# A change to a kernel

A Trainium2 kernel in raw Bass. Each change is traced through the code before it is run; then its result is given, and at the end why.

## The inputs

From the reference program:

~~~python
kernel_name = 'mk_adj_preln_d4_adj_r2_f3cd3f'
~~~

The reference program's inputs, by name, type and shape:

~~~text
x: float32 [2048, 512]
adj: float32 [2048, 2048]
L0_gnn_W_seq: float32 [512, 512]
L0_gnn_a1: float32 [32]
L0_gnn_a2: float32 [32]
L0_gnn_W_out: float32 [512, 512]
L0_gnn_b_out: float32 [512]
L1_gnn_W1: float32 [512, 64]
L1_gnn_W2: float32 [64, 64]
L1_gnn_W3: float32 [512, 64]
L1_gnn_U1_0: float32 [512, 512]
L1_gnn_U1_1: float32 [512, 512]
L1_gnn_U2_0: float32 [512, 512]
L1_gnn_U2_1: float32 [512, 512]
L1_gnn_gamma: float32 [512]
L1_gnn_beta: float32 [512]
L2_gnn_W: float32 [8, 512, 64]
L2_gnn_a1: float32 [8, 64]
L2_gnn_a2: float32 [8, 64]
L2_gnn_W1: float32 [256, 512]
L2_gnn_b1: float32 [256]
L2_gnn_W2: float32 [128, 256]
L2_gnn_b2: float32 [128]
L2_gnn_W3: float32 [256, 128]
L2_gnn_b3: float32 [256]
L2_gnn_W4: float32 [512, 256]
L2_gnn_b4: float32 [512]
L3_gnn_W_q: float32 [512, 512]
L3_gnn_b_q: float32 [512]
L3_gnn_W_k: float32 [512, 512]
L3_gnn_b_k: float32 [512]
L3_gnn_W_v: float32 [512, 512]
L3_gnn_b_v: float32 [512]
~~~

## The kernel

This version passes the check below. Parts that the changes do not touch are left out, as marked.

~~~python
from contextlib import ExitStack
import numpy as np
import concourse.bass as bass
from concourse import mybir
F32 = mybir.dt.float32
BF16 = mybir.dt.bfloat16
ALU = mybir.AluOpType
ACT = mybir.ActivationFunctionType
AX = mybir.AxisListType
N = 2048
D = 512
P = 128
NT = N // P
KC = D // P
PARTS = 3
EPS = 1e-5
class Link:
    def __init__(self, eng, sem, base=0):
        self.eng, self.sem, self.base, self.k = eng, sem, base, 0
    def __call__(self, ins):
        self.k += 1
        ins.then_inc(self.sem, 1)
        self.eng.wait_ge(self.sem, self.base + self.k)
# ... lines 24 to 33 left out
def cols(t, width):
    return bass.ds(t * width, width)
class Program:
# ... lines 37 to 50 left out
    def sb(self, name, shape, dt=F32):
        return self.ctx.enter_context(self.nc.sbuf_tensor(f"{name}_{self.n}", shape, dt))
    def ps(self, name, shape, dt=F32):
        return self.ctx.enter_context(self.nc.psum_tensor(f"{name}_{self.n}", shape, dt))
    def sem(self, name):
        sem = self.nc.alloc_semaphore(f"{name}_{self.n}")
        if not name.rstrip("01").endswith("stored"):
            self.sems.append(sem)
        return sem
    def passed(self, eng):
        eng.sem_inc(self.ticks, 1)
    def block(self):
        return self.ctx.enter_context(self.nc.Block())
# ... lines 64 to 67 left out
        block = pr.block()
# ... lines 69 to 79 left out
def transpose_adjacency(pr, c, adj, adjT_dram):
    nc = pr.nc
    adjT = c["adjT"]
    with pr.stage():
        raw = [pr.sb(f"raw{u}", [P, N]) for u in range(2)]
        cast = [pr.sb(f"cast{u}", [P, N], BF16) for u in range(2)]
        turned = [pr.ps(f"turned{u}", [P, NT, P], BF16) for u in range(2)]
        loaded = [pr.sem(f"loaded{u}") for u in range(2)]
        cast_done = pr.sem("cast_done")
        turn_done = pr.sem("turn_done")
        kept = pr.sem("kept")
        stored = pr.sem("stored")
        block = pr.block()
# ... lines 93 to 104 left out
        def _(dve):
            dve.sem_inc(cast_done, 2)
            with dve.Fori(0, NT // 2) as i:
                for u in range(2):
                    dve.wait_ge(loaded[u], 16 * i + 16)
                    dve.wait_ge(turn_done, 2 * i + u + 1)
                    nc.vector.tensor_copy(cast[u][:], raw[u][:]).then_inc(cast_done, 1)
# ... lines 112 to 122 left out
        def _(act):
            act.sem_inc(kept, 2)
            with act.Fori(0, NT // 2) as i:
                for u in range(2):
                    act.wait_ge(turn_done, 2 * i + u + 3)
                    nc.scalar.copy(adjT[:, :, cols(2 * i + u, P)], turned[u][:]).then_inc(kept, 1)
def reload_adjacency(pr, c, adjT_dram):
    with pr.stage():
        loaded = pr.sem("loaded")
        block = pr.block()
        @block.sync
# ... lines 134 to 139 stand in the diff
    x = [pr.sb(f"x{u}", [P, D]) for u in range(2)]
    h = [pr.sb(f"h{u}", [P, D]) for u in range(2)]
# ... lines 142 to 149 left out
    turn_done, hT_done = pr.sem("turn_done"), pr.sem("hT_done")
    order = pr.sem("order")
    def load(sp):
        for u in range(2):
            sp.dma_start(x[u][:], x_dram[cols(u, P), :]).then_inc(x_loaded[u], 16)
        with sp.Fori(1, NT // 2) as i:
            for u in range(2):
                sp.wait_ge(h_done, 2 * i + u + 1)
                sp.dma_start(x[u][:], x_dram[cols(2 * i + u, P), :]).then_inc(x_loaded[u], 16)
    def dve_step(dve, i, u, h_used, h_stored=None):
        link = Link(dve, order, (2 * i + u) * 4)
# ... lines 161 to 190 left out
def heads_project(pr, c, x_dram, w, a1, a2, seq_dram, scores, H, DH):
    nc = pr.nc
    with pr.stage():
        f = norm_and_turn(pr, c, x_dram)
        wsb = pr.sb("w", [P, KC, D])
        arow = pr.sb("arow", [P, 2, D])
        seq = [pr.sb(f"seq{u}", [P, D]) for u in range(2)]
        prod = [pr.sb(f"prod{v}", [P, H, DH]) for v in range(2)]
        proj = [pr.ps(f"proj{u}", [P, D]) for u in range(2)]
        w_loaded, a_loaded = pr.sem("w_loaded"), pr.sem("a_loaded")
        proj_done, seq_done, scored = pr.sem("proj_done"), pr.sem("seq_done"), pr.sem("scored")
        stored = [pr.sem(f"stored{u}") for u in range(2)]
        order = pr.sem("order_scores")
        block = pr.block()
        @block.sync
        def _(sp):
            sp.dma_start(wsb[:], w.rearrange("(k p) n -> p k n", p=P)).then_inc(w_loaded, 16)
            for v, a in enumerate((a1, a2)):
                sp.dma_start(arow[:, v, :], a.broadcast_to([P, D])).then_inc(a_loaded, 16)
            f["load"](sp)
        @block.gpsimd
        def _(pool):
            with pool.Fori(0, NT // 2) as i:
                for u in range(2):
                    pool.wait_ge(seq_done, 2 * i + u + 3)
                    pool.dma_start(seq_dram[cols(2 * i + u, P), :], seq[u][:]).then_inc(stored[u], 16)
            for u in range(2):
                pool.wait_ge(stored[u], 16 * (NT // 2))
# ... lines 219 to 241 left out
            pe.sem_inc(f["turn_done"], 2)
# ... lines 243 to 254 left out
        def _(act):
# ... lines 256 to 260 left out
            def copy_out(i, u):
                t = 2 * i + u
                act.wait_ge(proj_done, t + 3)
                act.wait_ge(scored, t + 1)
# ... lines 265 to 270 stand in the diff
        top = pr.sb("top", [P, H])
        top_all = pr.sb("top_all", [P, H])
# ... lines 273 to 275 left out
        order, top_done, all_done = pr.sem("order"), pr.sem("top_done"), pr.sem("all_done")
        turn_done, rows_done, stored = pr.sem("turn_done"), pr.sem("rows_done"), pr.sem("stored")
        a, b = scores[:, 0], scores[:, 1]
        wide = top_all[:].unsqueeze(1).broadcast_to([P, NT, H])
        block = pr.block()
        @block.vector
        def _(dve):
# ... lines 283 to 288 stand in the diff
            link(nc.vector.tensor_tensor(work[1][:], a, wide, ALU.add))
            link(nc.vector.tensor_scalar(work[2][:], work[1][:], 0.0, None, ALU.min))
            link(nc.vector.tensor_scalar(work[1][:], work[1][:], 0.0, None, ALU.max))
        @block.gpsimd
        def _(pool):
            pool.wait_ge(top_done, 1)
            nc.gpsimd.partition_all_reduce(top_all[:], top[:], P, bass.bass_isa.ReduceOp.max).then_inc(all_done, 1)
        @block.tensor
        def _(pe):
            for t in range(NT):
                ins = nc.tensor.transpose(turned[:, t, :], scores[:, 0, t, :], c["id32"][:])
            ins.then_inc(turn_done, 1)
# ... lines 301 to 310 left out
        def _(sp):
            sp.wait_ge(rows_done, 1)
            sp.dma_start(arow_dram[0:H, :], rows[:]).then_inc(stored, 16)
            sp.wait_ge(stored, 16)
def heads_attend(pr, c, fac, seq_dram, arow_dram, hid_dram, H, DH, g, HG):
    nc = pr.nc
    adjT = c["adjT"]
    W = DH + 1
    CG = HG * DH
    per = 512 // (2 * W)
    banks = -(-NT // per)
    h0 = g * HG
# ... lines 323 to 381 stand in the diff
            total = [t0, t1]
            total_done, T_done = pr.sem("total_done"), pr.sem("T_done")
            with nc.Block() as block:
# ... lines 385 to 397 left out
                def _(act):
                    act.sem_inc(T_done, 2)
                    with act.Fori(0, NT // 2) as i:
# ... lines 401 to 407 stand in the diff
        q = pr.sb("q", [P, NT, W])
# ... lines 409 to 465 stand in the diff
                    for m in range(NM):
                        j = NM * jq + m
                        pe.wait_ge(mask_done, h * NT + j + 1)
                        for t in range(NT):
                            for p in range(PARTS):
                                ins = nc.tensor.matmul(acc[t // per][:, t % per].rearrange("p v w -> p (v w)"),
                                                       M[m][:, t * P:(t + 1) * P],
                                                       R[:, bass.ds(j, 1), p, cols(h, 2 * W)].rearrange("p t w -> p (t w)"),
# ... lines 474 to 490 stand in the diff
            for buf, src, sem in sp_loads:
                eng.dma_start(buf[u][:], src(u)).then_inc(sem[u], 16)
        with eng.Fori(1, NT // 2) as i:
            for u in range(2):
                for s in freed:
                    eng.wait_ge(s, 2 * i + u + 1)
                for buf, src, sem in sp_loads:
                    eng.dma_start(buf[u][:], src(2 * i + u)).then_inc(sem[u], 16)
# ... lines 499 to 503 left out
        hid, x, y, low, e = ([pr.sb(f"{n}{u}", [P, D]) for u in range(2)] for n in ("hid", "x", "y", "low", "e"))
# ... lines 505 to 509 left out
        turn_done, hT_done, prod_done, low_done, e_done, out_done, order, order2 = (
            pr.sem(n) for n in ("turn_done", "hT_done", "prod_done", "low_done", "e_done", "out_done", "order", "order_sum"))
        block = pr.block()
        @block.sync
        def _(sp):
            sp.dma_start(wsb[:], w.rearrange("(k p) n -> p k n", p=P)).then_inc(w_loaded, 16)
            sp.dma_start(bsb[:], brow.broadcast_to([P, D])).then_inc(w_loaded, 16)
            tile_loads(pr, [(hid, lambda t: hid_dram[cols(t, P), :], hid_loaded),
                            (x, lambda t: x_dram[cols(t, P), :], x_loaded)])(sp, [out_done])
        @block.gpsimd
        def _(pool):
            with pool.Fori(0, NT // 2) as i:
                for u in range(2):
                    pool.wait_ge(out_done, 2 * i + u + 3)
                    pool.dma_start(out_dram[cols(2 * i + u, P), :], y[u][:]).then_inc(stored[u], 16)
            for u in range(2):
                pool.wait_ge(stored[u], 16 * (NT // 2))
# ... lines 527 to 584 left out
def features_keys(pr, c, x_dram, h_dram, w1, w2, w3, QW, K):
    nc = pr.nc
    with pr.stage():
        f = norm_and_turn(pr, c, x_dram)
        w1s, w3s, w2s = pr.sb("w1", [P, KC, 64]), pr.sb("w3", [P, KC, 64]), pr.sb("w2", [64, 64])
# ... lines 590 to 595 left out
        block = pr.block()
        @block.sync
        def _(sp):
            sp.dma_start(w1s[:], w1.rearrange("(k p) n -> p k n", p=P)).then_inc(w_loaded, 16)
            sp.dma_start(w3s[:], w3.rearrange("(k p) n -> p k n", p=P)).then_inc(w_loaded, 16)
            sp.dma_start(w2s[:], w2).then_inc(w_loaded, 16)
            f["load"](sp)
        @block.gpsimd
        def _(pool):
            with pool.Fori(0, NT // 2) as i:
                for u in range(2):
                    pool.wait_ge(f["h_done"], 2 * i + u + 3)
                    pool.dma_start(h_dram[cols(2 * i + u, P), :], f["h"][u][:]).then_inc(stored[u], 16)
            for u in range(2):
                pool.wait_ge(stored[u], 16 * (NT // 2))
        @block.vector
        def _(dve):
            dve.sem_inc(f["h_done"], 2)
            with dve.Fori(0, NT // 2) as i:
                for u in range(2):
                    f["dve_step"](dve, i, u, [f["turn_done"]], stored)
        @block.tensor
        def _(pe):
            pe.sem_inc(f["turn_done"], 2)
# ... lines 620 to 635 left out
        def _(act):
# ... lines 637 to 640 left out
            def copy_out(i, u):
                t = 2 * i + u
                act.wait_ge(kq_done, t + 3)
                nc.scalar.copy(qT[:], kq[:, 1, :]).then_inc(q_done, 1)
                nc.scalar.copy(K[:, cols(t, P)], kq[:, 0, :])
                act.wait_ge(qw_done, t + 1)
                nc.scalar.copy(QW[:, cols(t, P)], qw[:]).then_inc(copied, 1)
            one_ahead(act, front, copy_out)
def walk(pr, c, s, xf_dram, xf_new, z_dram, z_new, u1):
    nc = pr.nc
# ... lines 651 to 686 stand in the diff
        inv = [pr.sb(f"inv{u}", [P, 1]) for u in range(2)]
        acc = [pr.ps(f"acc{u}", [P, D]) for u in range(2)]
# ... lines 689 to 694 left out
        acc_done, new_done, turn_done, nT_done, prod_done, z_done, order = (
            pr.sem(n) for n in ("acc_done", "new_done", "turn_done", "nT_done", "prod_done", "z_done", "order_walk"))
        block = pr.block()
        @block.sync
        def _(sp):
            sp.dma_start(usb[:], u1.rearrange("(k p) n -> p k n", p=P)).then_inc(u_loaded, 16)
            tile_loads(pr, [(xf, lambda t: xf_dram[cols(t, P), :], xf_loaded),
                            (z, lambda t: z_dram[cols(t, P), :], z_loaded)])(sp, [new_done, z_done])
# ... lines 703 to 758 left out
        def _(dve):
            dve.sem_inc(new_done, 2)
            dve.sem_inc(z_done, 2)
            with dve.Fori(0, NT // 2) as i:
                for u in range(2):
# ... lines 764 to 772 left out
                    nc.vector.tensor_scalar(new[u][:], new[u][:], inv[u][:, 0:1], None, ALU.mult).then_inc(new_done, 1)
                    dve.wait_ge(prod_done, t + 3)
                    dve.wait_ge(z_loaded[u], 16 * i + 16)
# ... lines 776 to 785 stand in the diff
    with pr.stage():
# ... lines 787 to 791 left out
        usb = pr.sb("u2", [P, KC, D])
        w1s, w3s, w2s = pr.sb("w1", [P, KC, 64]), pr.sb("w3", [P, KC, 64]), pr.sb("w2", [64, 64])
# ... lines 794 to 796 left out
        mx, nmx, S, goal, lo, th, F, hit, kept, low_sum, unres, thr = (
            pr.sb(n, [P, G]) for n in ("mx", "nmx", "S", "goal", "lo", "th", "F", "hit", "kept", "low_sum", "unres", "thr"))
        inv = [pr.sb(f"inv{u}", [P, G]) for u in range(2)]
        top8, sum8a, sum8b, in8 = (pr.sb(n, [P, G, 8]) for n in ("top8", "sum8a", "sum8b", "in8"))
        flag, flagT = pr.sb("flag", [P, 32]), pr.sb("flagT", [P, 32])
        flag1, flag4 = pr.sb("flag1", [P, 1]), pr.sb("flag4", [1, 4])
        flagi = pr.sb("flagi", [1, 1], mybir.dt.int32)
# ... lines 804 to 807 left out
        o = pr.ps("o", [P, D])
# ... lines 809 to 818 stand in the diff
        def in_groups(eng, ahead, behind):
# ... lines 820 to 961 left out
        def _(dve):
            def halve(Ev, k, link):
                link(nc.vector.tensor_scalar(th[:], lo[:], ratio[:, bass.ds(k, 1)], None, ALU.mult))
                for u in range(G):
                    ins = nc.vector.scalar_tensor_tensor(out=junk[u], in0=Ev[:, u, :], scalar=th[:, u:u + 1],
                                                         in1=Ev[:, u, :], op0=ALU.is_ge, op1=ALU.mult,
                                                         accum_out=F[:, u:u + 1])
                link(ins)
# ... lines 970 to 977 stand in the diff
                                                        accum_out=low_sum[:, u:u + 1]))
                    pr.passed(dve)
# ... lines 980 to 989 left out
                link(nc.vector.tensor_copy(unres[:].unsqueeze(2), in8[:, :, 7:8]))
                link(nc.vector.tensor_scalar(in8[:, :, 0:7], in8[:, :, 0:7], -4.0, 4.0, ALU.mult, ALU.add))
# ... lines 992 to 999 stand in the diff
                for u in range(G):
                    t = G * g + u
                    dve.wait_ge(logits_kept, t + 1)
                    link(nc.vector.tensor_reduce(mx[:, u:u + 1], Ev[:, u, :], AX.X, ALU.max))
                    nc.vector.tensor_scalar(nmx[:, u:u + 1], mx[:, u:u + 1], -1.0, None, ALU.mult).then_inc(max_done, 1)
                dve.wait_ge(exp_done, G * (g + 1))
# ... lines 1006 to 1034 stand in the diff
                                                         in1=Ev[:, u, :], op0=ALU.is_ge, op1=ALU.mult,
                                                         accum_out=kept[:, u:u + 1]).then_inc(masked, 1)
                dve.wait_ge(masked, G * (g + 1))
                nc.vector.reciprocal(inv[v][:], kept[:]).then_inc(inv_done, 1)
                dve.wait_ge(inv_done, g + 1)
                link.k += 1
                dve.sem_inc(order, 1)
# ... lines 1042 to 1055 left out
        r_loaded, mv_done, std_done, out_done, order, order2 = (
            pr.sem(n) for n in ("r_loaded", "mv_done", "std_done", "out_done", "order", "order_stats"))
        block = pr.block()
        @block.sync
        def _(sp):
            sp.dma_start(rows[:, 0, :], gamma.broadcast_to([P, D])).then_inc(r_loaded, 16)
            sp.dma_start(rows[:, 1, :], beta.broadcast_to([P, D])).then_inc(r_loaded, 16)
            tile_loads(pr, [(z, lambda t: z_dram[cols(t, P), :], z_loaded),
                            (x, lambda t: x_dram[cols(t, P), :], x_loaded)])(sp, [out_done])
# ... lines 1065 to 1073 left out
        def _(act):
            with act.Fori(0, NT // 2) as i:
                for u in range(2):
                    act.wait_ge(mv_done, 2 * i + u + 1)
                    nc.scalar.activation(std[u][:], mv[u][:, 1:2], ACT.Sqrt, bias=c["eps"][:, 0:1]).then_inc(std_done, 1)
# ... lines 1079 to 1103 left out
        w1s, w2s, w3s, w4s = (pr.sb("w1", [P, KC, 256]), pr.sb("w2", [P, 2, 128]), pr.sb("w3", [P, 256]),
                              pr.sb("w4", [P, 2, D]))
        b1s, b2s, b3s, b4s = pr.sb("b1", [P, 2]), pr.sb("b2", [P, 1]), pr.sb("b3", [P, 2]), pr.sb("b4", [P, D])
        hid, x, low, e, y = ([pr.sb(f"{n}{u}", [P, D]) for u in range(2)] for n in ("hid", "x", "low", "e", "y"))
# ... lines 1108 to 1113 left out
        low_done, e_done, elu_done, turn_done, hT_done, out_done, order, order2 = (
            pr.sem(n) for n in ("low_done", "e_done", "elu_done", "turn_done", "hT_done", "out_done", "order", "order_sum"))
        l_done = [pr.sem(f"l{k}_done") for k in range(1, 5)]
        r_done = [pr.sem(f"r{k}_done") for k in range(1, 4)]
        block = pr.block()
# ... lines 1119 to 1218 left out
        block = pr.block()
# ... lines 1220 to 1246 left out
            pe.sem_inc(f["turn_done"], 2)
# ... lines 1248 to 1292 left out
        mx, nmx, S, inv = ([pr.sb(f"{n}{u}", [P, 1]) for u in range(2)] for n in ("mx", "nmx", "S", "inv"))
# ... lines 1294 to 1296 left out
        q_loaded, a_loaded, x_loaded, stored = ([pr.sem(f"{n}{u}") for u in range(2)]
                                                for n in ("q_loaded", "a_loaded", "x_loaded", "stored"))
        z_done, z_read, max_done, exp_done, turn_done, quad_done, pv_done, out_done, order, order2 = (
            pr.sem(n) for n in ("z_done", "z_read", "max_done", "exp_done", "turn_done", "quad_done", "pv_done",
                                "out_done", "order", "order_result"))
        block = pr.block()
        @block.sync
        def _(sp):
            tile_loads(pr, [(qT, lambda t: q_dram[cols(t, P), :].rearrange("p (k n) -> p k n", n=P), q_loaded),
                            (a, lambda t: adj[cols(t, P), :], a_loaded),
                            (x, lambda t: x_dram[cols(t, P), :], x_loaded)])(sp, [z_done, out_done])
# ... lines 1308 to 1405 left out
    ins = {"x": a["x"], "adj": a["adj"]}
# ... lines 1407 to 1429 left out
def build(nc, ins, out, stop=99):
    pr = Program(nc)
    root = ExitStack()
    with root:
        def sb(name, shape, dt=F32):
            return root.enter_context(nc.sbuf_tensor(name, shape, dt))
        def dram(name, shape=(N, D), dt=F32):
            return nc.dram_tensor(name, list(shape), dt, kind="Internal").ap()
        c = dict(id32=sb("id32", [P, P]), id16=sb("id16", [P, P], BF16), ones16=sb("ones16", [P, 2], BF16),
                 zero16=sb("zero16", [P, 512], BF16), eps=sb("eps", [P, 1]))
        adjT_dram = dram("adjT_dram", [N, N], BF16)
        seq_dram, hid_dram = dram("seq_dram"), dram("hid_dram")
        arow_dram = dram("arow_dram", [16, N])
# ... lines 1443 to 1453 stand in the diff
                    heads_attend(pr, c, fac, seq_dram, arow_dram, hid_dram, H, DH, g, H // groups)
        with nc.sbuf_tensor("adjT", [P, NT, N], BF16) as adjT:
# ... lines 1456 to 1459 left out
            if stop == 0:
                return
# ... lines 1462 to 1475 stand in the diff
        with nc.sbuf_tensor("adjT2", [P, NT, N], BF16) as adjT:
            c["adjT"] = adjT
# ... lines 1478 to 1482 left out
        with nc.sbuf_tensor("kT", [P, KC, N], F32) as kT, nc.sbuf_tensor("V", [P, NT, D], F32) as V:
# ... lines 1484 to 1490 left out
    ins = {k[3:]: nc.dram_tensor(k, v.shape, mybir.dt.from_np(v.dtype), kind="ExternalInput").ap()
           for k, v in arrays.items()}
# ... lines 1493 to 1496 left out
~~~

## The check

Each version is built for the chip and then run in the instruction-level simulator with its race detector on. The run must end, and the outputs must be finite and agree with the reference within bounds. A version can fail by a data race, a semaphore race, a deadlock, NaN or inf, wrong values, a read of memory that it has not written, or a refusal by the build. The simulator fills memory that was never written with NaN and refuses most reads of bytes that still belong to an earlier tile.

## Change 1, to the kernel above

~~~diff
--- before.py
+++ after.py
@@ -134,6 +134,14 @@
         def _(sp):
             sp.dma_start(c["adjT"][:], adjT_dram.rearrange("(t p) n -> p t n", p=P)).then_inc(loaded, 16)
             sp.wait_ge(loaded, 16)
+def carry(pr, dst, src):
+    with pr.stage():
+        carried = pr.sem("carried_stored")
+        block = pr.block()
+        @block.sync
+        def _(sp):
+            sp.dma_start(dst, src).then_inc(carried, 16)
+            sp.wait_ge(carried, 16)
 def norm_and_turn(pr, c, x_dram, h_dram=None):
     nc = pr.nc
     f = {}
@@ -265,6 +273,7 @@
                 act.wait_ge(stored[u], 16 * i)
                 nc.scalar.copy(seq[u][:], proj[u][:]).then_inc(seq_done, 1)
             one_ahead(act, front, copy_out)
+STEEP = 2.0 ** 60
 def heads_factors(pr, c, scores, fac, arow_dram, H):
     nc = pr.nc
     with pr.stage():
@@ -283,6 +292,7 @@
             link = Link(dve, order)
             nc.vector.tensor_reduce(top[:], b.rearrange("p t h -> p h t"), AX.X, ALU.max).then_inc(top_done, 1)
             nc.vector.tensor_scalar(fac[:, 4], b, -1.0, None, ALU.mult)
+            nc.vector.tensor_scalar(fac[:, 5], b, STEEP, None, ALU.mult)
             dve.wait_ge(all_done, 1)
             nc.vector.tensor_tensor(work[0][:], b, wide, ALU.subtract).then_inc(order, 1)
             link.k += 1
@@ -323,59 +333,51 @@
     with pr.stage():
         R = pr.sb("R", [P, NT, PARTS, HG * 2 * W], BF16)
         T = pr.sb("T", [P, NT, HG, W])
-        hid = pr.sb("hid", [P, NT, HG, DH])
-        with pr.nc.sbuf_tensor(f"split0_{pr.n}", [P, HG, 2, W], F32) as r0, \
-                pr.nc.sbuf_tensor(f"split1_{pr.n}", [P, HG, 2, W], F32) as r1, \
-                pr.nc.sbuf_tensor(f"seq0_{pr.n}", [P, HG, DH], F32) as s0, \
-                pr.nc.sbuf_tensor(f"seq1_{pr.n}", [P, HG, DH], F32) as s1:
-            rest, seq = [r0, r1], [s0, s1]
-            loaded = [pr.sem(f"loaded{u}") for u in range(2)]
-            order, hi_done, split_done = pr.sem("order"), pr.sem("hi_done"), pr.sem("split_done")
+        with ExitStack() as split:
+            rest = [split.enter_context(nc.sbuf_tensor(f"split{b}_{pr.n}", [P, HG, 2, W], F32)) for b in range(4)]
+            seq = [split.enter_context(nc.sbuf_tensor(f"seq{b}_{pr.n}", [P, HG, DH], F32)) for b in range(4)]
+            loaded, rest_done, hi_done = ([pr.sem(f"{n}{b}") for b in range(4)] for n in ("loaded", "rest_done", "hi_done"))
+            STEPS = 1 + PARTS
             with nc.Block() as block:
                 @block.sync
                 def _(sp):
-                    for u in range(2):
-                        sp.dma_start(seq[u][:], seq_dram[cols(u, P), g * CG:(g + 1) * CG]
-                                     .rearrange("p (h d) -> p h d", d=DH)).then_inc(loaded[u], 16)
-                    with sp.Fori(1, NT // 2) as i:
-                        for u in range(2):
-                            sp.wait_ge(split_done, 2 * i + u + 1)
-                            sp.dma_start(seq[u][:], seq_dram[cols(2 * i + u, P), g * CG:(g + 1) * CG]
-                                         .rearrange("p (h d) -> p h d", d=DH)).then_inc(loaded[u], 16)
+                    def load(i, b):
+                        sp.dma_start(seq[b][:], seq_dram[cols(4 * i + b, P), g * CG:(g + 1) * CG]
+                                     .rearrange("p (h d) -> p h d", d=DH)).then_inc(loaded[b], 16)
+                    for b in range(4):
+                        load(0, b)
+                    with sp.Fori(1, NT // 4) as i:
+                        for b in range(4):
+                            sp.wait_ge(rest_done[b], (i - 1) * STEPS + 2)
+                            load(i, b)
                 @block.vector
                 def _(dve):
-                    dve.sem_inc(split_done, 2)
-                    with dve.Fori(0, NT // 2) as i:
-                        for u in range(2):
-                            t = 2 * i + u
-                            dve.wait_ge(loaded[u], 16 * i + 16)
-                            dve.wait_ge(hi_done, (t + 1) * PARTS)
-                            link = Link(dve, order, t * (3 + PARTS))
-                            for v in range(2):
-                                factor = fac[:, v, t, h0:h0 + HG].unsqueeze(2)
-                                nc.vector.tensor_tensor(rest[u][:, :, v, 0:DH], seq[u][:],
-                                                        factor.broadcast_to([P, HG, DH]), ALU.mult).then_inc(order, 1)
-                                ins = nc.vector.tensor_copy(rest[u][:, :, v, DH:W], factor)
-                                if v == 0:
-                                    ins.then_inc(order, 1)
-                            link.k = 3
-                            link(ins)
+                    with dve.Fori(0, NT // 4) as i:
+                        for pair in ((0, 1), (2, 3)):
+                            for b in pair:
+                                t = 4 * i + b
+                                dve.wait_ge(loaded[b], 16 * i + 16)
+                                dve.wait_ge(hi_done[b], i * PARTS)
+                                factor = fac[:, 0:2, t, h0:h0 + HG].rearrange("p v h -> p h v").unsqueeze(3)
+                                nc.vector.tensor_tensor(rest[b][:, :, :, 0:DH],
+                                                        seq[b][:].unsqueeze(2).broadcast_to([P, HG, 2, DH]),
+                                                        factor.broadcast_to([P, HG, 2, DH]), ALU.mult).then_inc(rest_done[b], 1)
+                                nc.vector.tensor_copy(rest[b][:, :, :, DH:W], factor).then_inc(rest_done[b], 1)
                             for p in range(1, PARTS):
-                                dve.wait_ge(hi_done, (t + 2) * PARTS + p)
-                                link(nc.vector.tensor_tensor(rest[u][:].rearrange("p h v w -> p (h v w)"),
-                                                             rest[u][:].rearrange("p h v w -> p (h v w)"),
-                                                             R[:, t, p - 1, :], ALU.subtract))
-                            dve.sem_inc(split_done, 1)
+                                for b in pair:
+                                    dve.wait_ge(hi_done[b], i * PARTS + p)
+                                    nc.vector.tensor_tensor(rest[b][:].rearrange("p h v w -> p (h v w)"),
+                                                            rest[b][:].rearrange("p h v w -> p (h v w)"),
+                                                            R[:, 4 * i + b, p - 1, :], ALU.subtract).then_inc(rest_done[b], 1)
                 @block.scalar
                 def _(act):
-                    act.sem_inc(hi_done, 2 * PARTS)
-                    with act.Fori(0, NT // 2) as i:
-                        for u in range(2):
-                            t = 2 * i + u
+                    with act.Fori(0, NT // 4) as i:
+                        for pair in ((0, 1), (2, 3)):
                             for p in range(PARTS):
-                                act.wait_ge(order, t * (3 + PARTS) + 4 + p)
-                                nc.scalar.copy(R[:, t, p, :], rest[u][:].rearrange("p h v w -> p (h v w)")) \
-                                    .then_inc(hi_done, 1)
+                                for b in pair:
+                                    act.wait_ge(rest_done[b], i * STEPS + 2 + p)
+                                    nc.scalar.copy(R[:, 4 * i + b, p, :], rest[b][:].rearrange("p h v w -> p (h v w)")) \
+                                        .then_inc(hi_done[b], 1)
         R5 = R[:].rearrange("p t s (h v w) -> p t s h v w", v=2, w=W)
         with nc.psum_tensor(f"total0_{pr.n}", [P, HG * W], F32) as t0, \
                 nc.psum_tensor(f"total1_{pr.n}", [P, HG * W], F32) as t1:
@@ -401,7 +403,9 @@
                         for u in range(2):
                             act.wait_ge(total_done, 2 * i + u + 1)
                             nc.scalar.copy(T[:, 2 * i + u].rearrange("p h w -> p (h w)"), total[u][:]).then_inc(T_done, 1)
-        NM = 4
+        NM = 8
+        BY_ACT = [j for j in range(NT) if j % 4 != 3]
+        LEAD = 4
         arow = [pr.sb(f"arow{u}", [P, N]) for u in range(2)]
         M = [pr.sb(f"M{m}", [P, N], BF16) for m in range(NM)]
         S = pr.sb("S", [P, NT, 2, W])
@@ -409,57 +413,85 @@
         den = pr.sb("den", [P, NT, 1])
         acc = [pr.ps(f"acc{k}", [P, per, 2, W]) for k in range(banks)]
         a_loaded = [pr.sem(f"a_loaded{u}") for u in range(2)]
-        mask_done, mask_used = pr.sem("mask_done"), pr.sem("mask_used")
+        raw_done, mask_done, mask_used = pr.sem("raw_done"), pr.sem("mask_done"), pr.sem("mask_used")
         sums_done, sums_read, mixed = pr.sem("sums_done"), pr.sem("sums_read"), pr.sem("mixed")
         order = pr.sem("order_mix")
         block = pr.block()
         hid_stored = pr.sem("hid_stored")
+        def in_heads(eng, start, rest, end):
+            start(0, 0)
+            with eng.Fori(0, HG // 2 - 1) as i:
+                rest(2 * i, 0)
+                start(2 * i + 1, 1)
+                end(2 * i)
+                rest(2 * i + 1, 1)
+                start(2 * i + 2, 0)
+                end(2 * i + 1)
+            rest(HG - 2, 0)
+            start(HG - 1, 1)
+            end(HG - 2)
+            rest(HG - 1, 1)
+            end(HG - 1)
+        def loads_of(h, u):
+            return 8 * h + 16 - 8 * u
         @block.sync
         def _(sp):
             for u in range(2):
                 sp.dma_start(arow[u][:], arow_dram[h0 + u:h0 + u + 1, :].broadcast_to([P, N])).then_inc(a_loaded[u], 16)
-            with sp.Fori(1, HG // 2) as i:
-                for u in range(2):
-                    sp.wait_ge(mask_done, (2 * i + u - 1) * NT)
-                    sp.dma_start(arow[u][:], arow_dram[bass.ds(h0 + 2 * i + u, 1), :].broadcast_to([P, N])) \
+            def store(h):
+                sp.wait_ge(mixed, h + 1)
+                sp.dma_start(hid_dram.rearrange("(t p) n -> p t n", p=P)[:, :, cols(h + h0, DH)],
+                             T[:, :, bass.ds(h, 1), 0:DH].rearrange("p t h w -> p t (h w)")).then_inc(hid_stored, 16)
+            with sp.Fori(0, HG // 2 - 1) as i:
+                for u in range(2):
+                    h = 2 * i + u
+                    sp.wait_ge(mask_done, (h + 1) * NT)
+                    sp.dma_start(arow[u][:], arow_dram[bass.ds(h + h0 + 2, 1), :].broadcast_to([P, N])) \
                         .then_inc(a_loaded[u], 16)
-            sp.wait_ge(mixed, HG)
-            sp.dma_start(hid_dram.rearrange("(t p) n -> p t n", p=P)[:, :, g * CG:(g + 1) * CG],
-                         hid[:].rearrange("p t h d -> p t (h d)")).then_inc(hid_stored, 16)
-            sp.wait_ge(hid_stored, 16)
+                    store(h)
+            store(HG - 2)
+            store(HG - 1)
+            sp.wait_ge(hid_stored, 16 * HG)
         @block.vector
         def _(dve):
-            with dve.Fori(0, HG // 2) as i:
-                for u in range(2):
-                    h = 2 * i + u
-                    dve.wait_ge(a_loaded[u], 16 * i + 16)
-                    for j in range(NT):
+            def masks(h, u, js):
+                for j in js:
+                    if j in BY_ACT:
+                        dve.wait_ge(raw_done, h * len(BY_ACT) + BY_ACT.index(j) + 1)
+                        ins = nc.vector.tensor_tensor(M[j % NM][:], M[j % NM][:], adjT[:, j, :], ALU.min)
+                    else:
                         dve.wait_ge(mask_used, h * NT + j + 1)
-                        nc.vector.scalar_tensor_tensor(out=M[j % NM][:], in0=arow[u][:],
-                                                       scalar=fac[:, 4, j, bass.ds(h0 + h, 1)],
-                                                       in1=adjT[:, j, :], op0=ALU.is_gt, op1=ALU.mult) \
-                            .then_inc(mask_done, 1)
-                    dve.wait_ge(sums_read, (h + 1) * banks)
-                    link = Link(dve, order, h * 5)
-                    link(nc.vector.tensor_tensor(q[:], T[:, :, bass.ds(h, 1), :].rearrange("p t h w -> p t (h w)"),
-                                                 S[:, :, 1, :], ALU.subtract))
-                    nc.vector.tensor_tensor(q[:], q[:], fac[:, 3, :, bass.ds(h0 + h, 1)].broadcast_to([P, NT, W]),
-                                            ALU.mult).then_inc(order, 1)
-                    link.k += 1
-                    link(nc.vector.tensor_tensor(S[:, :, 0, :], S[:, :, 0, :],
-                                                 fac[:, 2, :, bass.ds(h0 + h, 1)].broadcast_to([P, NT, W]), ALU.mult))
-                    link(nc.vector.tensor_tensor(q[:], q[:], S[:, :, 0, :], ALU.add))
-                    link(nc.vector.reciprocal(den[:], q[:, :, DH:W]))
-                    nc.vector.tensor_tensor(hid[:, :, bass.ds(h, 1), :].rearrange("p t h d -> p t (h d)"),
-                                            q[:, :, 0:DH], den[:].broadcast_to([P, NT, DH]), ALU.mult) \
-                        .then_inc(mixed, 1)
-                    dve.wait_ge(mixed, h + 1)
+                        ins = nc.vector.scalar_tensor_tensor(out=M[j % NM][:], in0=arow[u][:],
+                                                             scalar=fac[:, 4, j, bass.ds(h0 + h, 1)],
+                                                             in1=adjT[:, j, :], op0=ALU.is_gt, op1=ALU.mult)
+                    ins.then_inc(mask_done, 1)
+            def start(h, u):
+                dve.wait_ge(a_loaded[u], loads_of(h, u))
+                masks(h, u, range(LEAD))
+            def rest(h, u):
+                masks(h, u, range(LEAD, NT))
+            def mix(h):
+                dve.wait_ge(sums_read, (h + 1) * banks)
+                link = Link(dve, order, h * 5)
+                Th = T[:, :, bass.ds(h, 1), :].rearrange("p t h w -> p t (h w)")
+                link(nc.vector.tensor_tensor(q[:], Th, S[:, :, 1, :], ALU.subtract))
+                nc.vector.tensor_tensor(q[:], q[:], fac[:, 3, :, bass.ds(h0 + h, 1)].broadcast_to([P, NT, W]),
+                                        ALU.mult).then_inc(order, 1)
+                link.k += 1
+                link(nc.vector.tensor_tensor(S[:, :, 0, :], S[:, :, 0, :],
+                                             fac[:, 2, :, bass.ds(h0 + h, 1)].broadcast_to([P, NT, W]), ALU.mult))
+                link(nc.vector.tensor_tensor(q[:], q[:], S[:, :, 0, :], ALU.add))
+                link(nc.vector.reciprocal(den[:], q[:, :, DH:W]))
+                nc.vector.tensor_tensor(Th[:, :, 0:DH], q[:, :, 0:DH], den[:].broadcast_to([P, NT, DH]), ALU.mult) \
+                    .then_inc(mixed, 1)
+                dve.wait_ge(mixed, h + 1)
+            in_heads(dve, start, rest, mix)
         @block.tensor
         def _(pe):
             pe.sem_inc(mask_used, NM)
             with pe.Fori(0, HG) as h:
-                pe.wait_ge(sums_read, h * banks)
                 for k in range(banks):
+                    pe.wait_ge(sums_read, h * banks + k)
                     nc.tensor.matmul(acc[k][:].rearrange("p i v w -> p (i v w)"), c["zero16"][:, 0:P],
                                      c["zero16"][:, 0:per * 2 * W], start=True, stop=False, skip_group_check=True)
                 with pe.Fori(0, NT // NM) as jq:
@@ -474,17 +506,29 @@
                                                        start=False, stop=False, skip_group_check=True)
                         ins.then_inc(mask_used, 1)
                 for k in range(banks):
-                    ins = nc.tensor.matmul(acc[k][:].rearrange("p i v w -> p (i v w)"), c["zero16"][:, 0:P],
-                                           c["zero16"][:, 0:per * 2 * W], start=False, stop=True, skip_group_check=True)
-                ins.then_inc(sums_done, 1)
+                    nc.tensor.matmul(acc[k][:].rearrange("p i v w -> p (i v w)"), c["zero16"][:, 0:P],
+                                     c["zero16"][:, 0:per * 2 * W], start=False, stop=True,
+                                     skip_group_check=True).then_inc(sums_done, 1)
         @block.scalar
         def _(act):
-            with act.Fori(0, HG) as h:
-                act.wait_ge(sums_done, h + 1)
+            def raw(h, u, js):
+                for j in js:
+                    if j in BY_ACT:
+                        act.wait_ge(mask_used, h * NT + j + 1)
+                        nc.scalar.activation(M[j % NM][:], arow[u][:], ACT.Relu,
+                                             bias=fac[:, 5, j, bass.ds(h0 + h, 1)], scale=STEEP).then_inc(raw_done, 1)
+            def start(h, u):
+                act.wait_ge(a_loaded[u], loads_of(h, u))
+                raw(h, u, range(LEAD))
+            def rest(h, u):
+                raw(h, u, range(LEAD, NT))
+            def copy_sums(h):
                 act.wait_ge(mixed, h)
                 for k in range(banks):
                     n = min(per, NT - k * per)
+                    act.wait_ge(sums_done, h * banks + k + 1)
                     nc.scalar.copy(S[:, k * per:k * per + n], acc[k][:, 0:n]).then_inc(sums_read, 1)
+            in_heads(act, start, rest, copy_sums)
 def tile_loads(pr, sp_loads):
     def run(eng, freed):
         for u in range(2):
@@ -651,36 +695,38 @@
     adjT = c["adjT"]
     with pr.stage():
         XP = pr.sb("XP", [P, NT, PARTS, D], BF16)
-        with nc.sbuf_tensor(f"rest0_{pr.n}", [P, D], F32) as r0, nc.sbuf_tensor(f"rest1_{pr.n}", [P, D], F32) as r1:
-            rest = [r0, r1]
-            loaded = [pr.sem(f"loaded{u}") for u in range(2)]
-            order, cast_done, split_done = pr.sem("order"), pr.sem("cast_done"), pr.sem("split_done")
+        with ExitStack() as split:
+            rest = [split.enter_context(nc.sbuf_tensor(f"rest{b}_{pr.n}", [P, D], F32)) for b in range(4)]
+            loaded, rest_done, cast_done = ([pr.sem(f"{n}{b}") for b in range(4)] for n in ("loaded", "rest_done", "cast_done"))
             with nc.Block() as block:
                 @block.sync
                 def _(sp):
-                    tile_loads(pr, [(rest, lambda t: xf_dram[cols(t, P), :], loaded)])(sp, [split_done])
+                    for b in range(4):
+                        sp.dma_start(rest[b][:], xf_dram[cols(b, P), :]).then_inc(loaded[b], 16)
+                    with sp.Fori(1, NT // 4) as i:
+                        for b in range(4):
+                            sp.wait_ge(cast_done[b], i * PARTS)
+                            sp.dma_start(rest[b][:], xf_dram[cols(4 * i + b, P), :]).then_inc(loaded[b], 16)
                 @block.vector
                 def _(dve):
-                    with dve.Fori(0, NT // 2) as i:
-                        for u in range(2):
-                            t = 2 * i + u
-                            dve.wait_ge(loaded[u], 16 * i + 16)
+                    with dve.Fori(0, NT // 4) as i:
+                        for pair in ((0, 1), (2, 3)):
                             for p in range(1, PARTS):
-                                dve.wait_ge(cast_done, t * (PARTS - 1) + p)
-                                nc.vector.tensor_tensor(rest[u][:], rest[u][:], XP[:, t, p - 1, :], ALU.subtract) \
-                                    .then_inc(order, 1)
+                                for b in pair:
+                                    dve.wait_ge(cast_done[b], i * PARTS + p)
+                                    nc.vector.tensor_tensor(rest[b][:], rest[b][:], XP[:, 4 * i + b, p - 1, :],
+                                                            ALU.subtract).then_inc(rest_done[b], 1)
                 @block.scalar
                 def _(act):
-                    act.sem_inc(split_done, 2)
-                    with act.Fori(0, NT // 2) as i:
-                        for u in range(2):
-                            t = 2 * i + u
-                            act.wait_ge(loaded[u], 16 * i + 16)
+                    with act.Fori(0, NT // 4) as i:
+                        for pair in ((0, 1), (2, 3)):
                             for p in range(PARTS):
-                                if p:
-                                    act.wait_ge(order, t * (PARTS - 1) + p)
-                                nc.scalar.copy(XP[:, t, p, :], rest[u][:]) \
-                                    .then_inc(cast_done if p < PARTS - 1 else split_done, 1)
+                                for b in pair:
+                                    if p:
+                                        act.wait_ge(rest_done[b], i * (PARTS - 1) + p)
+                                    else:
+                                        act.wait_ge(loaded[b], 16 * i + 16)
+                                    nc.scalar.copy(XP[:, 4 * i + b, p, :], rest[b][:]).then_inc(cast_done[b], 1)
         usb = pr.sb("u1", [P, KC, D])
         xf, z, new, zo = ([pr.sb(f"{n}{u}", [P, D]) for u in range(2)] for n in ("xf", "z", "new", "zo"))
         nT = [pr.sb(f"nT{u}", [P, KC, P]) for u in range(2)]
@@ -776,10 +822,9 @@
                     dve.wait_ge(z_stored[u], 16 * i)
                     nc.vector.tensor_tensor(zo[u][:], prod[:], z[u][:], ALU.add).then_inc(z_done, 1)
 P_TOP = 0.9
-FIRST = 13
 ALL = 24
 WIDTH = 9.94
-def top_attention(pr, c, last, xa_dram, xa_new, z_dram, z_new, u2, QW, K, w1, w2, w3, QWn, Kn):
+def top_attention(pr, c, first, last, xa_dram, xa_new, z_dram, z_new, u2, QW, K, w1, w2, w3, QWn, Kn):
     nc = pr.nc
     G = 4
     NG = NT // G
@@ -809,10 +854,10 @@
         y = pr.ps("y", [P, D])
         w_loaded, x_loaded, steps_set = pr.sem("w_loaded"), pr.sem("x_loaded"), pr.sem("steps_set")
         z_loaded, n_stored, z_stored = ([pr.sem(f"{n}{u}") for u in range(2)] for n in ("z_loaded", "n_stored", "z_stored"))
-        (qs_done, logits_done, logits_kept, max_done, exp_done, masked, inv_done, order, order2, order3, turn_done, quad_done,
+        (qs_done, logits_done, logits_kept, max_done, exp_done, masked, inv_done, order, order2, order3, order4, turn_done, quad_done,
          pv_done, new_done, y_done, ys_done, z_done, kq_done, q_done, qw_done, copied) = (pr.sem(n) for n in (
              "qs_done", "logits_done", "logits_kept", "max_done", "exp_done", "masked", "inv_done", "order_group",
-             "order_rounds", "order_rest", "turn_done", "quad_done", "pv_done", "new_done", "y_done", "ys_done", "z_done",
+             "order_rounds", "order_next8", "order_rest", "turn_done", "quad_done", "pv_done", "new_done", "y_done", "ys_done", "z_done",
              "kq_done", "q_done", "qw_done", "copied"))
         QUADS = NT // 4 + 1
         block = pr.block()
@@ -970,8 +1015,9 @@
                 link(nc.vector.tensor_tensor(hit[:], F[:], goal[:], ALU.is_ge))
                 link(nc.vector.tensor_tensor(hit[:], hit[:], th[:], ALU.mult))
                 link(nc.vector.tensor_tensor(lo[:], lo[:], hit[:], ALU.max))
-            def single_out(Ev, halvings, link):
-                link(nc.vector.tensor_scalar(th[:], lo[:], float(np.exp(WIDTH / 2 ** halvings)) * (1 + 1e-6), None, ALU.mult))
+            def bracket_end(halvings):
+                return nc.vector.tensor_scalar(th[:], lo[:], float(np.exp(WIDTH / 2 ** halvings)) * (1 + 1e-6), None, ALU.mult)
+            def single_out(Ev, link):
                 for u in range(G):
                     link(nc.vector.scalar_tensor_tensor(out=below[u % 2][:], in0=Ev[:, u, :], scalar=th[:, u:u + 1],
                                                         in1=Ev[:, u, :], op0=ALU.is_lt, op1=ALU.mult,
@@ -992,8 +1038,20 @@
                 link(nc.vector.tensor_tensor(sum8b[:, :, 1:8], in8[:, :, 0:7], top8[:, :, 1:8], ALU.max))
                 link(nc.vector.tensor_copy(sum8b[:, :, 0:1], top8[:, :, 0:1]))
                 link(nc.vector.tensor_reduce(thr[:], sum8b[:], AX.X, ALU.min))
-            HALVE, SINGLE = 5, 23
-            BODY = G + 2 + SINGLE + 8 + 1
+                link(nc.vector.tensor_scalar(F[:], F[:], 0.0, None, ALU.is_le))
+                link(nc.vector.tensor_tensor(F[:], F[:], th[:], ALU.mult))
+                link(nc.vector.tensor_tensor(thr[:], thr[:], F[:], ALU.max))
+            def any_unresolved(link):
+                link(nc.vector.tensor_reduce(flag[:, 0:1], unres[:], AX.X, ALU.max))
+                link(nc.vector.transpose(flagT[:], flag[:]))
+                link(nc.vector.tensor_reduce(flag1[:], flagT[:], AX.X, ALU.max))
+                for q in range(4):
+                    link(nc.vector.tensor_copy(flag4[0:1, q:q + 1], flag1[32 * q:32 * q + 1, :]))
+                link(nc.vector.tensor_reduce(flagi[:], flag4[:], AX.X, ALU.max))
+                pr.passed(dve)
+                return dve.value_load(flagi[0:1, 0:1], min_val=0, max_val=1) > 0
+            HALVE, SINGLE, ANY = 5, 25, 8
+            BODY = G + 3 + SINGLE + ANY + 1
             def search(g, v):
                 Ev = E[v]
                 link = Link(dve, order, g * BODY)
@@ -1006,29 +1064,32 @@
                 link(nc.vector.memset(lo[:], float(np.exp(-WIDTH))))
                 link(nc.vector.tensor_scalar(goal[:], S[:], P_TOP, None, ALU.mult))
                 pr.passed(dve)
-                with dve.Fori(0, FIRST) as k:
-                    inner = Link(dve, order2, (g * FIRST + k) * HALVE)
+                with dve.Fori(0, first) as k:
+                    inner = Link(dve, order2, (g * first + k) * HALVE)
                     halve(Ev, k, inner)
                     assert inner.k == HALVE
+                link(bracket_end(first))
                 n = link.k
-                single_out(Ev, FIRST, link)
+                single_out(Ev, link)
                 assert link.k - n == SINGLE, link.k - n
-                link(nc.vector.tensor_reduce(flag[:, 0:1], unres[:], AX.X, ALU.max))
-                link(nc.vector.transpose(flagT[:], flag[:]))
-                link(nc.vector.tensor_reduce(flag1[:], flagT[:], AX.X, ALU.max))
-                for q in range(4):
-                    link(nc.vector.tensor_copy(flag4[0:1, q:q + 1], flag1[32 * q:32 * q + 1, :]))
-                link(nc.vector.tensor_reduce(flagi[:], flag4[:], AX.X, ALU.max))
-                pr.passed(dve)
-                with dve.If(dve.value_load(flagi[0:1, 0:1], min_val=0, max_val=1) > 0):
-                    with dve.Fori(FIRST, ALL) as k:
-                        inner = Link(dve, order3, (k - FIRST) * HALVE)
-                        halve(Ev, k, inner)
-                    inner = Link(dve, order3, (ALL - FIRST) * HALVE)
-                    single_out(Ev, ALL, inner)
-                    inner(nc.vector.tensor_tensor(hit[:], lo[:], thr[:], ALU.subtract))
-                    inner(nc.vector.tensor_tensor(hit[:], hit[:], unres[:], ALU.mult))
-                    inner(nc.vector.tensor_tensor(thr[:], thr[:], hit[:], ALU.add))
+                with dve.If(any_unresolved(link)):
+                    inner = Link(dve, order3)
+                    inner(nc.vector.tensor_tensor(hit[:].unsqueeze(2), top8[:, :, 7:8], unres[:].unsqueeze(2), ALU.mult))
+                    inner(nc.vector.tensor_scalar(unres[:], unres[:], -1.0, 1.0, ALU.mult, ALU.add))
+                    inner(nc.vector.tensor_tensor(th[:], th[:], unres[:], ALU.mult))
+                    inner(nc.vector.tensor_tensor(th[:], th[:], hit[:], ALU.max))
+                    single_out(Ev, inner)
+                    with dve.If(any_unresolved(inner)):
+                        with dve.Fori(first, ALL) as k:
+                            halve(Ev, k, Link(dve, order4, (k - first) * HALVE))
+                        rest = Link(dve, order4, (ALL - first) * HALVE)
+                        rest(bracket_end(ALL))
+                        single_out(Ev, rest)
+                        rest(nc.vector.tensor_tensor(hit[:], lo[:], unres[:], ALU.mult))
+                        rest(nc.vector.tensor_scalar(unres[:], unres[:], -1.0, 1.0, ALU.mult, ALU.add))
+                        rest(nc.vector.tensor_tensor(thr[:], thr[:], unres[:], ALU.mult))
+                        rest(nc.vector.tensor_tensor(thr[:], thr[:], hit[:], ALU.max))
+                        dve.sem_clear(order4)
                     dve.sem_clear(order3)
                 for u in range(G):
                     ins = nc.vector.scalar_tensor_tensor(out=Ev[:, u, :], in0=Ev[:, u, :], scalar=thr[:, u:u + 1],
@@ -1443,11 +1504,11 @@
         x1, x2, x3 = dram("x1"), dram("x2"), dram("x3")
         h_dram, xf1, xf2, xa1, xa2 = (dram(n) for n in ("h_dram", "xf1", "xf2", "xa1", "xa2"))
         z1, z2, z3, z4 = (dram(n) for n in ("z1", "z2", "z3", "z4"))
-        q_dram = dram("q_dram")
+        q_dram, keys_dram = dram("q_dram"), dram("keys_dram", [64, 2 * N])
         constants(pr, c)
         def heads_layer(x, w, a1, a2, H, DH, groups):
             with nc.sbuf_tensor(f"scores_{pr.n}", [P, 2, NT, H], F32) as scores, \
-                    nc.sbuf_tensor(f"fac_{pr.n}", [P, 5, NT, H], F32) as fac:
+                    nc.sbuf_tensor(f"fac_{pr.n}", [P, 6, NT, H], F32) as fac:
                 heads_project(pr, c, x, w, a1, a2, seq_dram, scores, H, DH)
                 heads_factors(pr, c, scores, fac, arow_dram, H)
                 for g in range(groups):
@@ -1462,14 +1523,15 @@
             w = [ins[f"l1_{n}"] for n in ("W1", "W2", "W3")]
             with nc.sbuf_tensor("keys", [64, 2, N], F32) as ks:
                 features_keys(pr, c, x1, h_dram, *w, ks[:, 0], ks[:, 1])
+                carry(pr, keys_dram, ks[:].rearrange("p v n -> p (v n)"))
             walk(pr, c, 0, h_dram, xf1, h_dram, z1, ins["l1_U1_0"])
             walk(pr, c, 1, xf1, xf2, z1, z2, ins["l1_U1_1"])
             if stop == 1:
                 return
         with nc.sbuf_tensor("keys2", [64, 4, N], F32) as ks:
-            features_keys(pr, c, x1, h_dram, *w, ks[:, 0], ks[:, 1])
-            top_attention(pr, c, False, h_dram, xa1, z2, z3, ins["l1_U2_0"], ks[:, 0], ks[:, 1], *w, ks[:, 2], ks[:, 3])
-            top_attention(pr, c, True, xa1, xa2, z3, z4, ins["l1_U2_1"], ks[:, 2], ks[:, 3], *w, None, None)
+            carry(pr, ks[:, 0:2, :].rearrange("p v n -> p (v n)"), keys_dram)
+            top_attention(pr, c, 8, False, h_dram, xa1, z2, z3, ins["l1_U2_0"], ks[:, 0], ks[:, 1], *w, ks[:, 2], ks[:, 3])
+            top_attention(pr, c, 10, True, xa1, xa2, z3, z4, ins["l1_U2_1"], ks[:, 2], ks[:, 3], *w, None, None)
         norm_add(pr, c, z4, x1, x2, ins["gamma"], ins["beta"])
         if stop == 2:
             return
~~~

### Trace

1. Hunks in order.
 - `carry`: new stage, one DMA, semaphore `carried_stored`.
 - `STEEP` and `fac[:, 5]`: one more DVE write in `heads_factors`.
 - Split in `heads_attend`: four buffers, with `loaded`, `rest_done`, `hi_done` per buffer. `hid` is removed.
 - Masks: `NM` 4 to 8, ACT makes raw masks for `BY_ACT`, `raw_done` is new, `in_heads` reorders heads, `T` takes the result, and SP stores per head.
 - PE: the `sums_read` wait moves into the bank loop, and `sums_done` counts per bank.
 - ACT: `copy_sums` waits per bank.
 - `walk` split: four buffers.
 - `top_attention`: `first` becomes a parameter, nested `If`, `order4`.
 - `build`: `fac` gets 6 planes, `keys_dram` is added, and keys are carried instead of recomputed.

2. `carry`. Are the shapes equal? `ks` is [64, 2, N], flattened to [64, 2N], and `keys_dram` is [64, 2 * N]. The reload goes into `ks[:, 0:2, :]`, the same shape. Each DMA is followed by `sp.wait_ge(carried, 16)`, so the bytes have landed when the stage ends.

3. Split in `heads_attend`, buffer b. Per trip `rest_done[b]` rises by 2 (product, factor copy) plus 2 (subtracts), which is `STEPS` = 4.
 - Trip 0: ACT p=0 waits 2, DVE p=1 waits `hi_done` 1, ACT p=1 waits 3, DVE p=2 waits 2, ACT p=2 waits 4.
 - Trip 1: DVE waits `hi_done` 3, so all three copies have read `rest[b]`. The SP reload waits (1-1)*4+2 = 2, after the product that reads `seq[b]`.
 - Trip 3: SP waits 10, DVE waits 9.
 The AP of the product has three free dims (HG, 2, DH) on each operand, which fits the three 3-D patterns. This closes.

4. `fac[:, 5]`. Who writes it before ACT reads it as `bias`? `nc.vector.tensor_scalar(fac[:, 5], b, STEEP, None, ALU.mult)` does, in the earlier factors stage, and `fac` now has 6 planes. The value is Relu(2^60·(arow + b)). Scaling by 2^60 is exact, so the sign matches `arow > -b`, and the minimum with an adjacency entry of 0 or 1 restores 0 or 1 unless the sum is positive and below 2^-60. The cast of the adjacency is seen; its drawn values are not.

5. Mask slots. For n = h*16 + j the slot is n % 8. `pe.sem_inc(mask_used, NM)` gives 8, and the wait is for n+1, so use n-8 has finished. ACT fills j=0 after `mask_used` ≥ 1; DVE takes the minimum after `raw_done` ≥ 1; at h=1, j=4 the index is 3, so the wait is 12+4 = 16. PE waits `mask_done` h*16 + j + 1. The order ACT, DVE, PE is closed by these counts.

6. `arow` loads. `loads_of(0,0)` = 16, `loads_of(1,1)` = 16, `loads_of(2,0)` = 32, `loads_of(3,1)` = 32: one load per use of each buffer. SP reloads after `mask_done` ≥ (h+1)*16, which also implies ACT's reads through `raw_done`. `store(0)` waits `mixed` ≥ 1, while the loads for heads 1 and 2 have already been issued, so SP does not block a start.

7. PE bank wait. New lines:
 `for k in range(banks):`
 `pe.wait_ge(sums_read, h * banks + k)`
 followed by the zeroing matmul into `acc[k]`. Can head 0 pass this loop? At h=0, k=0 the wait is 0 and passes. At h=0, k=1 it is `sums_read` ≥ 1. What raises `sums_read`? Its only increment in the block is ACT's `nc.scalar.copy(S[...], acc[k][:, 0:n]).then_inc(sums_read, 1)`, inside `copy_sums`. The PE, DVE, SP and ACT bodies are all printed; the only initial increment is of `mask_used`.

8. Does that copy come first? `copy_sums(0)` waits `sums_done` ≥ 1. `sums_done` is raised by the closing matmuls of head 0, which come after the mask loop on PE, behind the k=1 wait. PE therefore waits on ACT, and ACT on PE. The old wait, `h * banks`, was 0 at head 0. For reuse, bank k at head h needs (h-1)*banks + k + 1 copies, which is banks-1 less than the number written here.

9. Could `banks` be 1, leaving only k=0? `per = 512 // (2 * W)` and `banks = -(-NT // per)`. One bank needs per ≥ 16, so W ≤ 16 and DH ≤ 15. `seq_dram` has 512 columns cut as H heads of DH, and `arow_dram` has 16 rows indexed by head. With H ≤ 16, DH is at least 32: W=33, per=7, banks=3. With DH=64, W=65, per=3, banks=6. The head counts of the calls are left out, but every one that fills 512 columns gives at least 3 banks. The wait for 1 is reached.

10. What the others do meanwhile: DVE and ACT fill the eight slots of head 0 (j = 0 to 7). At j=8 ACT waits `mask_used` ≥ 9 while it stays at 8, because PE has used none; DVE waits on `raw_done`; SP waits on `mask_done` ≥ 16. No engine can move.

11. Remaining places, briefly. `walk`: `cast_done[b]` rises 3 per trip, and the reload waits i*3, after the last cast; subtract and cast alternate as in step 3. `single_out` gains three links and loses the bracket line, 23 - 1 + 3 = 25 = `SINGLE`. `BODY` = G+3+25+8+1, with `ANY` = 8 being reduce, transpose, reduce, four copies, reduce. `order4` is cleared in the inner branch and `order3` in the outer, each after linked waits on DVE. These come after the attention heads.

12. Weighing. The first fault met is the PE wait at head 0, bank 1 of the first `heads_attend`; it holds on every schedule, since no increment of `sums_read` can precede it. The mask chain and split before it look ordered. The forecast is a deadlock.

Verdict before the run: it deadlocks (chance of passing: 3 in 100).

### Result

The version deadlocked.

~~~text
DeadlockException: Deadlock detected!
simulate(): machine quiescent with 8 timeline(s) still parked — deadlock:
  Core 0: PE waits for ACT, ACT waits for PE.
  The program has branches, so an instruction said to be still to come may never run.
  Core 0: PE is stuck at I-1890 (Matmult, kernel.py:495): sums_read_5 (Sem150) is 0 and must be >= 1. ACT I-2664 (TensorCopy, kernel.py:530) would add 1, but comes 28 instructions after I-18949, where ACT is stuck; 11 more instructions would add to it.
  Core 0: ACT is stuck at I-18949 (FusedRegOps, just before kernel.py:518): mask_used_5 (Sem148) is 8 and must be >= 9. PE I-1978 (Matmult, kernel.py:503) would add 1, but comes 56 instructions after I-1890, where PE is stuck; 7 more instructions would add to it.
  Core 0: SP is stuck at I-18884 (FusedRegOps, just before kernel.py:449): mask_done_5 (Sem147) is 8 and must be >= 16. DVE I-1511 (TensorTensor, kernel.py:461) adds 1 on each pass of its loop, and DVE is stuck in that loop at I-1535; 59 more instructions would add to it.
  Core 0: DVE is stuck at I-1535 (TensorTensor, kernel.py:461): raw_done_5 (Sem146) is 6 and must be >= 7. ACT I-2538 (Activation, kernel.py:518) adds 1 on each pass of its loop, and ACT is stuck in that loop at I-18949; 44 more instructions would add to it.
  Core 0: PL is stuck at I-2889 (EventSemaphore, just before kernel.py:47): barrier_Pool_Activation_PE_DVE_SP_gather (Sem96) is 0 and mu
~~~

## Trying a fix

Steps 7 and 8 found this fault: at head 0, bank 1, PE waits for sums_read_5 (Sem150) to reach 1 while it is 0. ACT is parked at mask_used_5 (Sem148), 8 of 9, before its copies. The repair credits the free banks once and moves both readers of that count.

~~~diff
--- before.py
+++ after.py
@@ -472,5 +472,5 @@
                 masks(h, u, range(LEAD, NT))
             def mix(h):
-                dve.wait_ge(sums_read, (h + 1) * banks)
+                dve.wait_ge(sums_read, (h + 2) * banks)
                 link = Link(dve, order, h * 5)
                 Th = T[:, :, bass.ds(h, 1), :].rearrange("p t h w -> p t (h w)")
@@ -490,7 +490,8 @@
         def _(pe):
             pe.sem_inc(mask_used, NM)
+            pe.sem_inc(sums_read, banks)
             with pe.Fori(0, HG) as h:
                 for k in range(banks):
-                    pe.wait_ge(sums_read, h * banks + k)
+                    pe.wait_ge(sums_read, h * banks + k + 1)
                     nc.tensor.matmul(acc[k][:].rearrange("p i v w -> p (i v w)"), c["zero16"][:, 0:P],
                                      c["zero16"][:, 0:per * 2 * W], start=True, stop=False, skip_group_check=True)
~~~

With a credit of banks, head 0 needs k + 1 ≤ banks and passes; head h needs (h-1) * banks + k + 1 copies, just those up to its own bank's last copy. DVE at (h + 2) * banks still waits for all copies of head h. The risks are a count missed in left-out lines and a later fault in the new threshold search, hidden until now. The printed counts there close, so a pass is likely. Chance of passing: 82 in 100.

The patched version passed the check.

The run confirms that the credit of `banks` and the two moved waits end the deadlock with values in bounds; the patched version was not run on a chip. The patch cures the fault and gives up nothing: PE still waits bank by bank, and DVE still for all copies of its head. "The printed counts there close" rests for `SINGLE` partly on left-out lines, which its `assert` covers. No run tested each hunk alone.

## Why change 1 failed

The rule that decides the case comes from the code: a wait that only work behind it can satisfy never ends. The earlier kernel was protected by a single wait ahead of the bank loop, for `h * banks`, which asks nothing of head 0 and for all the copies of the head before at later heads. A chip would hang too; the Trainium skill's page on debugging hangs lists unsatisfiable semaphore waits as a cause.

The trace in hindsight. Steps 7 and 8 decided it and hold. Step 10 foretold the parked values, and the message agrees. Step 9 bounded `banks` without the left-out head counts. The message supports it: 12 copy instructions add to `sums_read`, and `in_heads` calls `end` at four places, so there are 3 banks there. Step 11 took its starting 23 from the printed `HALVE, SINGLE = 5, 23`, which the `assert` compares with the links made; some of the lines that make it up are left out. The patched version keeps the mask, split and search code and passed, which bears out steps 3 to 6 and 11 under this check, as far as the run takes the branches of the search, and not on the chip.

To carry over. When one wait before a loop over banks becomes one wait per bank, evaluate it for the first head at the second bank, and check that enough initial credit or earlier copies exist; a reuse count of (h-1)·banks + k + 1 needs a credit of banks if it is written as h·banks + k + 1.
